# A change to a kernel

A Trainium2 kernel in Tile. Each change is traced through the code before it is run; then its result is given, and at the end why.

## The inputs

From the reference program:

~~~python
kernel_name = 'mk_prb_d1_jaxref_r8_73d949'
_drawn_inputs = setup_inputs
def setup_inputs(seed: int=0):
    np.random.seed(seed)
    _w = jnp.asarray
    def _L0_attn_setup():
        import jax, jax.numpy as jnp
        import numpy as np
        from math import sqrt
        ROPE_BASE = 6000.0
        def _rope_tables(seq_len, rope_dim, dtype):
            inv_freq = 1.0 / ROPE_BASE ** (jnp.arange(0, rope_dim, 2, dtype=jnp.float32) / rope_dim)
            t = jnp.arange(seq_len, dtype=jnp.float32)
            freqs = jnp.outer(t, inv_freq)
            emb = jnp.concatenate([freqs, freqs], axis=-1)
            return (jnp.cos(emb).astype(dtype), jnp.sin(emb).astype(dtype))
        def _rotate_half(x):
            x1, x2 = jnp.split(x, 2, axis=-1)
            return jnp.concatenate([-x2, x1], axis=-1)
        key = jax.random.key(seed)
        k1, k2, k3 = jax.random.split(key, 3)
        B, S, D = (2, 256, 128)
        H, DK = (16, 64)
        x = jax.random.normal(k1, (B, S, D), dtype=jnp.float32)
        W_qkv = jax.random.normal(k2, (3, H, DK, D), dtype=jnp.float32) * 0.02
        W_o = jax.random.normal(k3, (D, H * DK), dtype=jnp.float32) * 0.02
        return {'x': x, 'W_qkv': W_qkv, 'W_o': W_o}
    _L0_attn_in = _L0_attn_setup()
    def _L0_ffn_setup():
        import jax, jax.numpy as jnp
        import numpy as np
        TOP_K = 2
        key = jax.random.key(seed)
        ks = jax.random.split(key, 5)
        B, T, D, F, E = (2, 256, 128, 512, 8)
        x = jax.random.normal(ks[0], (B, T, D), dtype=jnp.float32)
        router_w = jax.random.normal(ks[1], (D, E + 1), dtype=jnp.float32) * 0.02
        router_b = jax.random.normal(ks[2], (E + 1,), dtype=jnp.float32) * 0.02
        w1 = jax.random.normal(ks[3], (E, D, F), dtype=jnp.float32) * 0.02
        w2 = jax.random.normal(ks[4], (E, F, D), dtype=jnp.float32) * 0.02
        return {'x': x, 'router_w': router_w, 'router_b': router_b, 'w1': w1, 'w2': w2}
    _L0_ffn_in = _L0_ffn_setup()
    _d = {'L0_attn_x': _L0_attn_in['x'], 'L0_attn_W_qkv': _L0_attn_in['W_qkv'], 'L0_attn_W_o': _L0_attn_in['W_o'], 'L0_ffn_router_w': _L0_ffn_in['router_w'], 'L0_ffn_router_b': _L0_ffn_in['router_b'], 'L0_ffn_w1': _L0_ffn_in['w1'], 'L0_ffn_w2': _L0_ffn_in['w2']}
    _x0 = _d['L0_attn_x']
    _d['L0_attn_x'] = jax.random.normal(jax.random.fold_in(jax.random.key(seed), 1), (32, 256, 128), dtype=_x0.dtype)
    del _x0
    return _d
def setup_inputs(seed=0):
    import zlib
    import numpy as np
    out = dict(_drawn_inputs(seed))
    spreads = {}
    factors = {'L0_ffn_router_b': 4.64,
     'L0_ffn_w1': 5.693,
     'L0_ffn_w2': 5.602,
     'L0_attn_W_qkv': 2.808,
     'L0_attn_W_o': 2.831}
    for name, (base, spread) in spreads.items():
        noise = np.random.default_rng([zlib.crc32(name.encode()), seed]).standard_normal(out[name].shape)
        drawn = base * np.exp(spread * noise) if base else spread * noise
        out[name] = jnp.asarray(drawn.astype(out[name].dtype))
    for name, factor in factors.items():
        out[name] = (out[name] * factor).astype(out[name].dtype)
    return out
~~~

## The kernel

This version passes the check below.

~~~python
import math
from contextlib import ExitStack
import numpy as np
import concourse.bass as bass
import concourse.tile as tile
from concourse import mybir
from concourse.masks import make_identity
from concourse._compat import with_exitstack
F32 = mybir.dt.float32
F32R = mybir.dt.float32r
BF16 = mybir.dt.bfloat16
I32 = mybir.dt.int32
U32 = mybir.dt.uint32
AF = mybir.ActivationFunctionType
ALU = mybir.AluOpType
AX = mybir.AxisListType
PSUM = bass.MemoryType.PSUM
DRAM = bass.MemoryType.DRAM
P = 128
SEQ = 256
D = 128
H = 16
DK = 64
FF = 512
E = 8
E1 = 9
GT = 512
BLK = 512
BIG = 1.0e30
ROPE_BASE = 6000.0
def n_blocks(ntok):
    return 2 * ntok // BLK + E
@with_exitstack
def tile_attention_moe(
    ctx: ExitStack,
    tc: tile.TileContext,
    x: bass.AP,
    wqk: bass.AP,
    wv: bass.AP,
    wo: bass.AP,
    rw: bass.AP,
    rb: bass.AP,
    w1: bass.AP,
    w2: bass.AP,
    rope: bass.AP,
    mask: bass.AP,
    tri: bass.AP,
    iota: bass.AP,
    out: bass.AP,
):
    nc = tc.nc
    NB_, S_, D_ = x.shape
    NTOK = NB_ * S_
    NT = NTOK // P
    NG = NTOK // GT
    NBLK = n_blocks(NTOK)
    NSLOT = NBLK * BLK
    NJ = NTOK // BLK
    xf = x.rearrange("b s d -> (b s) d")
    of = out.rearrange("b s d -> (b s) d")
    def grp(ap, g):
        return ap[g * GT : (g + 1) * GT, :].rearrange("(n p) d -> p n d", p=P)
    dram = ctx.enter_context(tc.tile_pool(name="dram", bufs=1, space=DRAM))
    dr3 = ctx.enter_context(tc.tile_pool(name="dr3", bufs=3, space=DRAM))
    cp = ctx.enter_context(tc.tile_pool(name="cp", bufs=1))
    p1 = ctx.enter_context(tc.tile_pool(name="p1", bufs=1))
    p2 = ctx.enter_context(tc.tile_pool(name="p2", bufs=2))
    p3 = ctx.enter_context(tc.tile_pool(name="p3", bufs=3))
    p4 = ctx.enter_context(tc.tile_pool(name="p4", bufs=4))
    p6 = ctx.enter_context(tc.tile_pool(name="p6", bufs=6))
    psA = ctx.enter_context(tc.tile_pool(name="psA", bufs=2, space=PSUM))
    psS = ctx.enter_context(tc.tile_pool(name="psS", bufs=2, space=PSUM))
    psT = ctx.enter_context(tc.tile_pool(name="psT", bufs=2, space=PSUM))
    psO = ctx.enter_context(tc.tile_pool(name="psO", bufs=1, space=PSUM))
    psY = ctx.enter_context(tc.tile_pool(name="psY", bufs=1, space=PSUM))
    xnd = dram.tile([NTOK, D], F32, name="xnd")
    xnt = dram.tile([NG, P, 2, GT], F32, name="xnt")
    accd = dram.tile([NTOK, D], F32, name="accd")
    xg = dram.tile([NSLOT + NTOK, D], F32, name="xg")
    wsc = dram.tile([E * P, 4 * FF], F32, name="wsc")
    eps = cp.tile([P, 1], F32, name="eps")
    nc.vector.memset(eps, 1e-5)
    warm = cp.tile([P, 1], F32, name="warm")
    nc.scalar.activation(warm, eps, AF.Sqrt)
    ident = cp.tile([P, P], F32, name="ident")
    make_identity(nc, ident)
    rope_sb = cp.tile([P, 2, SEQ], F32, name="rope_sb")
    mask_sb = cp.tile([P, 384], F32, name="mask_sb")
    cosb = rope_sb[:, 0:1, :].to_broadcast([P, 2, SEQ])
    sinb = rope_sb[:, 1:2, :].to_broadcast([P, 2, SEQ])
    def split(hi, lo, src):
        nc.scalar.copy(hi, src)
        nc.vector.tensor_tensor(out=lo, in0=src, in1=hi.bitcast(F32), op=ALU.subtract)
    def mm3(ps, ah, al, bh, bl, first=True, last=True):
        nc.tensor.matmul(ps, ah, bh, start=first, stop=False)
        nc.tensor.matmul(ps, ah, bl, start=False, stop=False)
        nc.tensor.matmul(ps, al, bh, start=False, stop=last)
    NQK = 2 * 2 * 4 * P
    wqk_h = cp.tile([P, NQK], F32R, name="wqk_h")
    wqk_l = cp.tile([P, NQK], F32R, name="wqk_l")
    wv_h = cp.tile([P, H * DK], F32R, name="wv_h")
    wv_l = cp.tile([P, H * DK], F32R, name="wv_l")
    wo_h = cp.tile([P, 8, P], F32R, name="wo_h")
    wo_l = cp.tile([P, 8, P], F32R, name="wo_l")
    rw_hl = cp.tile([P, 2, 16], F32R, name="rw_hl")
    def load_split(hi, lo, src):
        n = src.shape[1]
        t = p2.tile([P, 1024], F32, tag="wt", name="wtmp")
        nc.sync.dma_start(t[:, :n], src)
        for c in range(0, n, 512):
            d = slice(c, min(n, c + 512))
            split(hi[:, d], lo[:, d], t[:, d])
    def wqk_half(hq):
        c = slice(hq * 1024, (hq + 1) * 1024)
        load_split(wqk_h[:, c], wqk_l[:, c], wqk[:, c])
    rwt = cp.tile([P, 16], F32, name="rwt")
    rbb = cp.tile([P, E1], F32, name="rbb")
    def weights_rest():
        nc.vector.memset(rwt, 0.0)
        nc.sync.dma_start(rwt[:, :E1], rw)
        split(rw_hl[:, 0], rw_hl[:, 1], rwt)
        nc.sync.dma_start(rbb, rb.partition_broadcast(P))
        load_split(wo_h.rearrange("p a b -> p (a b)"), wo_l.rearrange("p a b -> p (a b)"), wo)
    tri_sb = cp.tile([P, P], BF16, name="tri_sb")
    ones_sb = cp.tile([P, P], BF16, name="ones_sb")
    NIO = iota.shape[1]
    iota_sb = cp.tile([P, NIO], F32, name="iota_sb")
    def route_constants():
        trit = p2.tile([P, P], F32, tag="trit", name="trit", bufs=1)
        nc.sync.dma_start(trit, tri)
        nc.vector.tensor_copy(tri_sb, trit)
        nc.vector.memset(ones_sb, 1.0)
        nc.sync.dma_start(iota_sb, iota)
    io_e = iota_sb[:, 0:E1]
    io_blk = iota_sb[:, 16 : 16 + NBLK]
    io_thr = iota_sb[:, 16 + NBLK : 16 + NBLK + NJ]
    io_p = iota_sb[:, NIO - 1 : NIO]
    io_tri = iota_sb[:, NIO - 65 : NIO - 1]
    rstd = cp.tile([P, NT], F32, name="rstd")
    mv = cp.tile([P, NT, 2], F32, name="mv")
    def load_x(g):
        xt = p3.tile([P, 4, D], F32, tag="xt", name="xt")
        nc.sync.dma_start(xt, grp(xf, g))
        return xt
    def moments(g, xt, i0, i1):
        bs = [p4.tile([P, 6], F32, tag="bs", name="bs") for _ in range(i0, i1)]
        for i in range(i0, i1):
            nc.vector.bn_stats(out=bs[i - i0], in_=xt[:, i, :])
        for i in range(i0, i1):
            nc.vector.bn_aggr(out=mv[:, g * 4 + i, :], in_=bs[i - i0])
    def spread(g0, g1):
        sl = slice(g0 * 4, g1 * 4)
        nc.scalar.activation(rstd[:, sl], mv[:, sl, 1], AF.Sqrt, bias=eps)
        nc.vector.reciprocal(rstd[:, sl], rstd[:, sl])
    lg = cp.tile([P, NT, E1], F32, name="lg")
    FIRST, MIDDLE, TURN, LAST = range(4)
    later = {}
    now = [0]
    def after(n, point, f):
        later.setdefault((now[0] + n, point), []).append(f)
    def run(point):
        q = later.pop((now[0], point), [])
        if point == TURN and len(q) > 1:
            later.setdefault((now[0] + 1, point), [])[:0] = q[1:]
            q = q[:1]
        for f in q:
            f()
    def norm(g, xt, xn, i0, i1):
        for i in range(i0, i1):
            t = g * 4 + i
            nc.vector.tensor_scalar(
                out=xn[:, i, :], in0=xt[:, i, :], scalar1=mv[:, t, 0:1], scalar2=rstd[:, t : t + 1],
                op0=ALU.subtract, op1=ALU.mult,
            )
        if i1 == 4:
            nc.sync.dma_start(grp(xnd, g), xn)
    def new_xn():
        return p2.tile([P, 4, D], F32, tag="xn", name="xn")
    def turn_x(xn):
        ps = psA.tile([P, GT], F32, tag="psA", name="ps_xt")
        for i in range(4):
            nc.tensor.transpose(ps[:, i * P : (i + 1) * P], xn[:, i, :], ident)
        return ps
    def keep_x(g, ps):
        hl = p2.tile([P, 2, GT], F32R, tag="xhl", name="xhl")
        split(hl[:, 0, :], hl[:, 1, :], ps)
        nc.sync.dma_start(xnt[g], hl.bitcast(F32))
        return hl
    def logits(hl):
        pl = psA.tile([P, 4, 128], F32, tag="psA", name="ps_lg")
        for i in range(4):
            t = slice(i * P, (i + 1) * P)
            nc.tensor.matmul(pl[:, i, 0:32], hl[:, 0, t], rw_hl.rearrange("p a b -> p (a b)"), start=True, stop=False)
            nc.tensor.matmul(pl[:, i, 0:16], hl[:, 1, t], rw_hl[:, 0], start=False, stop=True)
        return pl
    def keep_logits(g, pl):
        dst = lg[:, g * 4 : g * 4 + 4, :]
        nc.vector.tensor_tensor(out=dst, in0=pl[:, :, 0:E1], in1=rbb.unsqueeze(1).to_broadcast([P, 4, E1]), op=ALU.add)
        nc.vector.tensor_tensor(out=dst, in0=pl[:, :, 16 : 16 + E1], in1=dst, op=ALU.add)
    rope_engine = [nc.gpsimd]
    def proj_steps(g, hq, ready=None):
        st = {}
        def load():
            hl = ready
            if hl is None:
                hl = p2.tile([P, 2, GT], F32R, tag="xhl2", name="xhl2")
                nc.sync.dma_start(hl.bitcast(F32), xnt[g])
            st["hl"] = hl
            st["dq"] = dr3.tile([8, DK, 2, GT], F32, tag="dq", name="dq")
            st["r1"] = p2.tile([P, 2, GT], F32, tag="r1", name="r1")
            st["r2"] = p2.tile([P, 2, GT], F32, tag="r2", name="r2")
            st["n"] = p1.tile([P, 2, 2, GT], F32, tag="nn", name="nn")
            st["qk"] = []
            st["v"] = p2.tile([P, 4, 8 * DK], F32, tag="v", name="v")
        def wcols(q, k):
            c = ((hq * 2 + q) * 4 + k) * P
            return wqk_h[:, c : c + P], wqk_l[:, c : c + P]
        def rot(q, k):
            hl = st["hl"]
            wh, wl = wcols(q, k)
            ps = psA.tile([P, 2, SEQ], F32, tag="psA", name="ps_x")
            mm3(ps, wh, wl, hl[:, 0, :], hl[:, 1, :])
            a = p2.tile([P, 2, SEQ], F32, tag=f"ma{k}", name="ma", bufs=1)
            b = p2.tile([P, 2, SEQ], F32, tag=f"mb{k}", name="mb", bufs=1)
            nc.vector.tensor_tensor(out=a, in0=ps, in1=cosb, op=ALU.mult)
            nc.vector.tensor_tensor(out=b, in0=ps, in1=sinb, op=ALU.mult)
            st["x", k] = (a, b)
            if k == 0:
                return
            (x1c, x1s), (x2c, x2s) = st["x", 0], st["x", 1]
            v = lambda t: t[:, q, :].rearrange("p (a b) -> p a b", a=2)
            eng = rope_engine[0]
            eng.tensor_tensor(out=v(st["r1"]), in0=x1c, in1=x2s, op=ALU.subtract)
            eng.tensor_tensor(out=v(st["r2"]), in0=x2c, in1=x1s, op=ALU.add)
            if q == 1:
                dv = st["dq"].rearrange("h r a b -> h r (a b)")
                f = lambda t: t.rearrange("p a b -> p (a b)")
                nc.sync.dma_start(dv[:, 0:16, :], f(st["r1"]))
                nc.sync.dma_start(dv[:, 16:32, :], f(st["r2"]))
        def keep(k):
            hl = st["hl"]
            for q in range(2):
                wh, wl = wcols(q, 2 + k)
                ps = psA.tile([P, GT], F32, tag="psA", name="ps_n")
                mm3(ps, wh, wl, hl[:, 0, :], hl[:, 1, :])
                nc.scalar.copy(st["n"][:, k, q, :], ps)
            dv = st["dq"].rearrange("h r a b -> h r (a b)")
            nc.sync.dma_start(dv[4 * k : 4 * k + 4, 32:64, :], st["n"][:, k].rearrange("p a b -> p (a b)"))
            src = st["dq"].rearrange("(j w) r a b -> (w r) j a b", w=2)
            for j in (2 * k, 2 * k + 1):
                qk = p6.tile([P, 2, GT], F32, tag="qk", name="qk")
                nc.sync.dma_start(qk, src[:, j])
                st["qk"].append(qk)
        def val(i):
            hl = st["hl"]
            ps = psA.tile([P, 8 * DK], F32, tag="psA", name="ps_v")
            c = slice(hq * 8 * DK, (hq + 1) * 8 * DK)
            t = slice(i * P, (i + 1) * P)
            mm3(ps, hl[:, 0, t], hl[:, 1, t], wv_h[:, c], wv_l[:, c])
            nc.scalar.copy(st["v"][:, i, :], ps)
        steps = [
            lambda: (load(), rot(0, 0)), lambda: rot(0, 1), lambda: (rot(1, 0), val(0)), lambda: (rot(1, 1), val(1)),
            lambda: keep(0), lambda: keep(1), lambda: val(2), lambda: val(3),
        ]
        st["parts"] = load, rot, keep, val
        return st, steps
    G_MIX = 11 * NG // 16
    mixed = {}
    ysum = {}
    class Step:
        pass
    def scores(p):
        qk, t0 = p.st["qk"][p.j], p.b * SEQ
        s = [psS.tile([P, 384], F32, tag="psS", name="ps_s") for _ in range(2)]
        for c in range(2):
            for w in range(2):
                r = slice(w * DK, (w + 1) * DK)
                o = s[w][:, 0:P] if c == 0 else s[w][:, P:384]
                nc.tensor.matmul(
                    o, qk[r, 0, t0 + c * P : t0 + (c + 1) * P], qk[r, 1, t0 : t0 + (c + 1) * P],
                    start=True, stop=True,
                )
        p.s = s
        p.nm = p4.tile([P, 4], F32, tag="nm", name="nm")
        p.sm = p4.tile([P, 4], F32, tag="sm", name="sm")
        p.pr = [p6.tile([P, 384], F32, tag="pr", name="pr") for _ in range(2)]
    COLS = (slice(0, P), slice(P, 384))
    def exps(p, c):
        q = COLS[c]
        for w in range(2):
            k = slice(2 * w + c, 2 * w + c + 1)
            s = p.s[w][:, q]
            nc.vector.tensor_tensor_reduce(
                out=s, in0=s, in1=mask_sb[:, q], scale=-0.125, scalar=3.0e38,
                op0=ALU.add, op1=ALU.min, accum_out=p.nm[:, k],
            )
            nc.scalar.activation(p.pr[w][:, q], s, AF.Exp, bias=p.nm[:, k], scale=-1.0, accum_out=p.sm[:, k])
    def normalise(p, w):
        if w == 0:
            p.rs = p4.tile([P, 4], F32, tag="rs", name="rs")
            nc.vector.reciprocal(p.rs, p.sm)
        for c in range(2):
            e = p.pr[w][:, COLS[c]]
            k = slice(2 * w + c, 2 * w + c + 1)
            nc.vector.tensor_scalar(out=e, in0=e, scalar1=p.rs[:, k], scalar2=None, op0=ALU.mult)
    def flip(p):
        p.pt = []
        for w in range(2):
            pt = psT.tile([P, 384], F32, tag="psT", name="ps_t")
            for c in range(3):
                nc.tensor.transpose(pt[:, c * P : (c + 1) * P], p.pr[w][:, c * P : (c + 1) * P], ident)
            p.pt.append(pt)
    def keep_flip(p):
        p.et = []
        for w in range(2):
            et = p4.tile([P, 384], F32, tag="et", name="et")
            nc.scalar.copy(et, p.pt[w])
            p.et.append(et)
    def mix_in(p):
        st, j, b, t0 = p.st, p.j, p.b, p.b * SEQ
        if b == 0:
            st["o"] = psO.tile([P, GT], F32, tag="psO", name="ps_o")
        p.po = po = st["o"]
        v = st["v"]
        for c in range(2):
            for w in range(2):
                et = p.et[w]
                oo = po[w * DK : (w + 1) * DK, t0 : t0 + SEQ]
                hc = (2 * j + w) * DK
                if c == 0:
                    nc.tensor.matmul(oo, v[:, 2 * b, hc : hc + DK], et[:, 0:SEQ], start=True, stop=False)
                else:
                    nc.tensor.matmul(oo[:, P:], v[:, 2 * b + 1, hc : hc + DK], et[:, SEQ:], start=False, stop=True)
    def keep_high(p):
        p.oh = p2.tile([P, GT], F32R, tag="oh", name="oh")
        nc.scalar.copy(p.oh, p.po)
    def keep_low(p):
        p.ol = p2.tile([P, GT], F32R, tag="ol", name="ol")
        nc.vector.tensor_tensor(out=p.ol, in0=p.po, in1=p.oh.bitcast(F32), op=ALU.subtract)
        after(1, MIDDLE, lambda: project(p.g, p.hq * 4 + p.j, p.oh, p.ol))
    def project(g, c, oh, ol):
        if c == 0:
            ysum[g] = psY.tile([P, GT], F32, tag="psY", name="ps_y")
        mm3(ysum[g], wo_h[:, c, :], wo_l[:, c, :], oh, ol, first=c == 0, last=c == 7)
        if c == 7:
            after(1, FIRST, lambda: keep_y(g))
    def keep_y(g):
        ys = p2.tile([P, GT], F32, tag="ys", name="ys")
        nc.scalar.copy(ys, ysum.pop(g))
        xt = mixed.pop(g) if g >= G_MIX else load_x(g)
        after(1, TURN, lambda: finish(g, ys, xt))
    def finish(g, ys, xt):
        ps = psA.tile([P, 4, P], F32, tag="psA", name="ps_at")
        for i in range(4):
            nc.tensor.transpose(ps[:, i, :], ys[:, i * P : (i + 1) * P], ident)
        def done():
            nc.vector.tensor_tensor(out=xt, in0=xt, in1=ps, op=ALU.add)
            nc.sync.dma_start(grp(of if g >= G_MIX else accd, g), xt)
        after(1, FIRST, done)
    gate = cp.tile([P, NT, 2], F32, name="gate")
    slot = cp.tile([P, 2, NT], I32, name="slot")
    bidx = cp.tile([P, NBLK], I32, name="bidx")
    zero = cp.tile([P, D], F32, name="zero")
    def zero_step(i):
        def f():
            if i == 0:
                nc.vector.memset(zero, 0.0)
            ins = nc.sync.dma_start(
                xg[i * 8 * P : (i + 1) * 8 * P, :].rearrange("(n p) d -> p n d", p=P),
                zero.unsqueeze(1).to_broadcast([P, 8, D]),
            )
            tc.keep_in_program_order(ins)
        return f
    def expert_steps(e):
        st = {}
        def load():
            st["t"] = p2.tile([P, 2, FF], F32, tag="wt", name="ewt")
            nc.sync.dma_start(st["t"][:, 0, :], w1[e])
            nc.sync.dma_start(st["t"][:, 1, :], w2[e])
            st["hl"] = p2.tile([P, 2, 2, FF], F32R, tag="wt", name="ehl")
            after(2, LAST, lambda: half(0))
            after(3, LAST, lambda: half(1))
        def half(i):
            hl = st["hl"]
            nc.scalar.copy(hl[:, 0, i], st["t"][:, i])
            nc.gpsimd.tensor_tensor(
                out=hl[:, 1, i], in0=st["t"][:, i], in1=hl[:, 0, i].bitcast(F32), op=ALU.subtract
            )
            if i == 1:
                nc.sync.dma_start(wsc[e * P : (e + 1) * P, :], hl.bitcast(F32).rearrange("p a b c -> p (a b c)"))
        return [load, None, None]
    rt = {}
    def route_softmax(g0, g1):
        n = (g1 - g0) * 4
        sl = slice(g0 * 4, g1 * 4)
        B3 = [P, n, E1]
        lv = lg[:, sl, :]
        r = p2.tile([P, NT], F32, tag="r_a", name="r_a")
        nc.vector.tensor_reduce(out=r[:, :n], in_=lv, axis=AX.X, op=ALU.max)
        nc.vector.tensor_tensor(out=lv, in0=lv, in1=r[:, :n].unsqueeze(2).to_broadcast(B3), op=ALU.subtract)
        nc.scalar.activation(lv, lv, AF.Exp)
        def second():
            q = p2.tile([P, NT], F32, tag="r_a", name="r_b")
            nc.vector.tensor_reduce(out=q[:, :n], in_=lv, axis=AX.X, op=ALU.add)
            nc.vector.reciprocal(q[:, :n], q[:, :n])
            nc.vector.tensor_tensor(out=lv, in0=lv, in1=q[:, :n].unsqueeze(2).to_broadcast(B3), op=ALU.mult)
        after(1, LAST, second)
    tix = cp.tile([P, 2, NT], F32, name="tix")
    def route_top(g):
        tv = p2.tile([P, 4, 8], F32, tag="r_tv", name="r_tv")
        ti = p2.tile([P, 4, 8], U32, tag="r_ti", name="r_ti")
        for i in range(4):
            pv = lg[:, g * 4 + i, :]
            nc.vector.max(out=tv[:, i, :], in_=pv)
            nc.vector.max_index(out=ti[:, i, :], in_max=tv[:, i, :], in_values=pv)
        sl = slice(g * 4, g * 4 + 4)
        nc.vector.tensor_copy(gate[:, sl, :], tv[:, :, 0:2])
        nc.vector.tensor_copy(tix[:, :, sl], ti[:, :, 0:2].rearrange("p a b -> p b a"))
    def route_steps():
        B3 = [P, NT, E1]
        n3 = NT * E1
        ns = {}
        def view(k, i):
            return ns["big"][k][:, i * n3 : (i + 1) * n3].rearrange("p (a b) -> p a b", b=E1)
        def s0():
            ns["big"] = [p2.tile([P, 4 * FF], F32, tag="wt", name="r_big") for _ in range(2)]
            ns["oh"] = oh = [view(0, 1), view(0, 2)]
            for c in range(2):
                nc.vector.tensor_tensor(
                    out=oh[c], in0=tix[:, c, :].unsqueeze(2).to_broadcast(B3),
                    in1=io_e.unsqueeze(1).to_broadcast(B3), op=ALU.is_equal,
                )
        def s1():
            oh = ns["oh"]
            ns["m"] = p1.tile(B3, BF16, tag="r_m", name="r_m")
            nc.vector.tensor_tensor(out=ns["m"], in0=oh[0], in1=oh[1], op=ALU.add)
        HT = min(32, NT)
        def count(dst, lhs):
            def f():
                for a in range(0, NT, HT):
                    ps = psA.tile([P, HT, E1], F32, tag="psA", name="ps_r")
                    nc.tensor.matmul(ps, lhs, ns["m"][:, a : a + HT, :], start=True, stop=True)
                    nc.vector.tensor_copy(view(*dst)[:, a : a + HT, :], ps)
            return f
        def scan(k, i):
            def f():
                cur = ns.get("cur", view(0, 0))
                nxt = view(1, 1 + i)
                nc.vector.tensor_copy(nxt[:, 0:k, :], cur[:, 0:k, :])
                nc.vector.tensor_tensor(out=nxt[:, k:, :], in0=cur[:, k:, :], in1=cur[:, : NT - k, :], op=ALU.add)
                ns["cur"] = nxt
            return f
        def s2():
            pre, cur, tot = view(1, 0), ns["cur"], view(0, 0)
            nc.vector.tensor_tensor(out=pre, in0=pre, in1=cur, op=ALU.add)
            nc.vector.tensor_tensor(out=pre, in0=pre, in1=tot, op=ALU.subtract)
        def s3():
            cnt = ns["cur"][:, NT - 1, 0:E]
            cmp_ = p1.tile([P, E, NJ], F32, tag="r_cmp", name="r_cmp")
            nc.vector.tensor_tensor(
                out=cmp_, in0=cnt.unsqueeze(2).to_broadcast([P, E, NJ]),
                in1=io_thr.unsqueeze(1).to_broadcast([P, E, NJ]), op=ALU.is_gt,
            )
            nb = p1.tile([P, E], F32, tag="r_nb", name="r_nb")
            nc.vector.tensor_reduce(out=nb, in_=cmp_, axis=AX.X, op=ALU.add)
            c2 = p1.tile([P, E, E], F32, tag="r_c2", name="r_c2")
            nc.vector.tensor_tensor(
                out=c2, in0=nb.unsqueeze(1).to_broadcast([P, E, E]),
                in1=io_tri.rearrange("p (a b) -> p a b", a=E), op=ALU.mult,
            )
            beg = p1.tile([P, E], F32, tag="r_beg", name="r_beg")
            end = p1.tile([P, E], F32, tag="r_end", name="r_end")
            nc.vector.tensor_reduce(out=beg, in_=c2, axis=AX.X, op=ALU.add)
            nc.vector.tensor_tensor(out=end, in0=beg, in1=nb, op=ALU.add)
            base = p1.tile([P, E1], F32, tag="r_base", name="r_base")
            nc.vector.memset(base, float(NSLOT))
            nc.vector.tensor_scalar(out=base[:, 0:E], in0=beg, scalar1=float(BLK), scalar2=None, op0=ALU.mult)
            ns["base"], ns["end"] = base, end
        def s4():
            pre = view(1, 0)
            nc.vector.tensor_tensor(out=pre, in0=pre, in1=ns["base"].unsqueeze(1).to_broadcast(B3), op=ALU.add)
        def s5(c):
            def f():
                oh = ns["oh"][c]
                t0 = p2.tile([P, NT], F32, tag="r_a", name="r_t0")
                nc.vector.tensor_tensor(out=oh, in0=oh, in1=view(1, 0), op=ALU.mult)
                nc.vector.tensor_reduce(out=t0, in_=oh, axis=AX.X, op=ALU.add)
                nc.vector.tensor_copy(slot[:, c, :], t0)
            return f
        def s6():
            be = ns["big"][0][:, 3 * n3 : 3 * n3 + NBLK * E].rearrange("p (a b) -> p a b", b=E)
            nc.vector.tensor_tensor(
                out=be, in0=io_blk.unsqueeze(2).to_broadcast([P, NBLK, E]),
                in1=ns["end"].unsqueeze(1).to_broadcast([P, NBLK, E]), op=ALU.is_ge,
            )
            ej = p1.tile([P, NBLK], F32, tag="r_ej", name="r_ej")
            nc.vector.tensor_reduce(out=ej, in_=be, axis=AX.X, op=ALU.add)
            nc.vector.tensor_scalar(out=ej, in0=ej, scalar1=float(E - 1), scalar2=float(P), op0=ALU.min, op1=ALU.mult)
            nc.vector.tensor_scalar(out=ej, in0=ej, scalar1=io_p, scalar2=None, op0=ALU.add)
            nc.vector.tensor_copy(bidx, ej)
        out_ = [s0, s1, count((1, 0), tri_sb), count((0, 0), ones_sb)]
        k, i = 1, 0
        while k < NT:
            out_.append(scan(k, i))
            k, i = 2 * k, 1 - i
        return out_ + [s2, s3, s4, s5(0), s5(1), s6]
    scattered = []
    row_dep = mybir.DependencyInfo(mybir.DependencyClass.Sync, mybir.DependencyReason.DATA)
    def scatter_steps(g):
        box = {}
        def load():
            box["xn"] = p2.tile([P, 4, D], F32, tag=("xb", "hg")[g % 2], name="xn_g")
            tc.keep_in_program_order(nc.gpsimd.dma_start(box["xn"], grp(xnd, g)))
        def one(i):
            t = g * 4 + i
            for c in range(2):
                ins = nc.gpsimd.indirect_dma_start(
                    out=xg[:, :], out_offset=bass.IndirectOffsetOnAxis(ap=slot[:, c, t : t + 1], axis=0),
                    in_=box["xn"][:, i, :], in_offset=None,
                )
                tc.declare_no_dep(ins.ins, group="scatter", reason="every row of xg is written once")
                tc.add_to_no_dep_group("scatter", ins.ins)
                scattered.append(ins.ins.name)
                tc.keep_in_program_order(ins)
        return load, [lambda i=i: one(i) for i in range(4)]
    def moe():
        wts, xbs, hls, hhs, pys = {}, {}, {}, {}, {}
        def fetch(j):
            wt = p2.tile([P, 2, 2, FF], F32R, tag=("wt", "wt", "v")[j % 3], name="wt")
            wts[j] = wt
            nc.gpsimd.indirect_dma_start(
                out=wt.bitcast(F32).rearrange("p a b c -> p (a b c)"), out_offset=None, in_=wsc[:, :],
                in_offset=bass.IndirectOffsetOnAxis(ap=bidx[:, j : j + 1], axis=0),
            )
        def fetch_x(j):
            xb = p2.tile([P, 4, D], F32, tag="xb", name="xb")
            eng = nc.gpsimd if j < 2 else nc.sync
            ins = eng.dma_start(xb, xg[j * BLK : (j + 1) * BLK, :].rearrange("(n p) d -> p n d", p=P))
            if j < 2:
                tc.keep_in_program_order(ins)
            xbs[j] = xb
            for name in scattered:
                tc.add_manual_dep(ins.ins, name, row_dep, reason="rows of every scatter")
        def turn(j):
            xb = xbs.pop(j)
            ps = psT.tile([P, BLK], F32, tag="psT", name="ps_xb")
            for i in range(4):
                nc.tensor.transpose(ps[:, i * P : (i + 1) * P], xb[:, i, :], ident)
            hl = p2.tile([P, 2, BLK], F32R, tag="xhl", name="xbl")
            split(hl[:, 0], hl[:, 1], ps)
            hls[j] = hl
        def front(j, f):
            wt, hl = wts[j], hls[j]
            fc = slice(f * P, (f + 1) * P)
            pool, tag = ((psA, "psA"), (psS, "psS"))[f % 2]
            ph = pool.tile([P, BLK], F32, tag=tag, name="ps_h")
            mm3(ph, wt[:, 0, 0, fc], wt[:, 1, 0, fc], hl[:, 0, :], hl[:, 1, :])
            hg = p2.tile([P, BLK], F32, tag="hg", name="hg")
            nc.scalar.activation(hg, ph, AF.Gelu)
            hh = p6.tile([P, 2, BLK], F32R, tag="qk", name="hh")
            nc.vector.tensor_copy(hh[:, 0], hg)
            nc.vector.tensor_tensor(out=hh[:, 1], in0=hg, in1=hh[:, 0].bitcast(F32), op=ALU.subtract)
            hhs[j, f] = hh
        def back(j, f):
            wt, hh = wts[j], hhs.pop((j, f))
            fc = slice(f * P, (f + 1) * P)
            if f == 0:
                pool, tag = ((psO, "psO"), (psY, "psY"))[j % 2]
                pys[j] = pool.tile([P, BLK], F32, tag=tag, name="ps_my")
            mm3(pys[j], wt[:, 0, 1, fc], wt[:, 1, 1, fc], hh[:, 0], hh[:, 1], first=f == 0, last=f == 3)
            if f == 3:
                ys = p2.tile([P, BLK], F32, tag="ys", name="mys")
                nc.scalar.copy(ys, pys.pop(j))
                pys[j] = ys
        def store(j):
            ys = pys.pop(j)
            pt = psT.tile([P, 4, P], F32, tag="psT", name="ps_yt")
            for i in range(4):
                nc.tensor.transpose(pt[:, i, :], ys[:, i * P : (i + 1) * P], ident)
            yt = p2.tile([P, 4, D], F32, tag="oh", name="yt")
            nc.scalar.copy(yt, pt)
            nc.sync.dma_start(xg[j * BLK : (j + 1) * BLK, :].rearrange("(n p) d -> p n d", p=P), yt)
        LAG = 3
        last = 4 * NBLK + LAG + 3
        def start():
            fetch(0)
            fetch(1)
            fetch_x(0)
            fetch_x(1)
        def step(i):
            if i == 0:
                turn(0)
            if i == 1:
                fetch(2)
            j, f = divmod(i, 4)
            if j < NBLK:
                if f == 1 and j + 2 < NBLK:
                    fetch_x(j + 2)
                if f == 1 and j + 1 < NBLK:
                    turn(j + 1)
                front(j, f)
            k = i - LAG
            if 0 <= k < 4 * NBLK:
                back(*divmod(k, 4))
                if k % 4 == 3 and k // 4 + 3 < NBLK:
                    fetch(k // 4 + 3)
            k -= 2
            if k >= 0 and k % 4 == 3:
                store(k // 4)
        return start, [lambda i=i: step(i) for i in range(last)]
    def combine_steps(g):
        box = {}
        def one(i):
            if i == 0:
                box["ac"] = p3.tile([P, 4, D], F32, tag="xt", name="xt")
                nc.sync.dma_start(box["ac"], grp(xf if g >= G_MIX else accd, g))
            if i % 2 == 0:
                box[i // 2] = p2.tile([P, 2, 2, D], F32, tag=("xb", "hg")[i // 2], name="yy")
            t = g * 4 + i
            for c in range(2):
                ins = nc.gpsimd.indirect_dma_start(
                    out=box[i // 2][:, i % 2, c, :], out_offset=None, in_=xg[:, :],
                    in_offset=bass.IndirectOffsetOnAxis(ap=slot[:, c, t : t + 1], axis=0),
                )
        def add(i):
            ac, yy = box["ac"], box[i // 2]
            t = g * 4 + i
            for c in range(2):
                ins = nc.vector.scalar_tensor_tensor(
                    out=ac[:, i, :], in0=yy[:, i % 2, c, :], scalar=gate[:, t, c : c + 1], in1=ac[:, i, :],
                    op0=ALU.mult, op1=ALU.add,
                )
                tc.keep_in_program_order(ins)
            if i == 3 and g >= G_MIX:
                mixed[g] = ac
            elif i == 3:
                nc.sync.dma_start(grp(of, g), ac)
        return [lambda i=i: one(i) for i in range(4)], [lambda i=i: add(i) for i in range(4)]
    AHEAD = 3
    LATEK = 1
    PLACE = 1
    units = [(g, hq) for g in range(NG) for hq in range(2)]
    sts, todo = {}, []
    with tc.manual_schedule(engines={mybir.EngineType.PE}):
        x0 = load_x(0)
        moments(0, x0, 0, 4)
        spread(0, 1)
        wqk_half(0)
        nc.sync.dma_start(rope_sb, rope)
        xn0 = new_xn()
        norm(0, x0, xn0, 0, 4)
        hl0 = keep_x(0, turn_x(xn0))
        sts[0], steps = proj_steps(*units[0], ready=hl0)
        load, rot, keep, val = sts[0]["parts"]
        load()
        rot(0, 0)
        rot(0, 1)
        load_split(wv_h, wv_l, wv)
        rot(1, 0)
        rot(1, 1)
        keep(0)
        keep(1)
        wqk_half(1)
        val(0)
        val(1)
        val(2)
        val(3)
        nc.sync.dma_start(mask_sb, mask)
        sts[1], todo = proj_steps(*units[1], ready=hl0)
        weights_rest()
        keep_logits(0, logits(hl0))
        for f in todo[:AHEAD]:
            f()
        todo = todo[AHEAD:]
        for g in (1, 2):
            moments(g, load_x(g), 0, 4)
        spread(1, 3)
    ctx.enter_context(
        tc.manual_schedule(engines={mybir.EngineType.PE, mybir.EngineType.Activation})
    )
    flow = []
    for u, (g, hq) in enumerate(units):
        for j in range(4):
            for b in range(2):
                p = Step()
                p.u, p.g, p.hq, p.j, p.b = u, g, hq, j, b
                flow.append(p)
    NF = len(flow)
    MID = G_MIX * 16
    flow[MID:MID] = [None] * 3
    def moments_flow(g):
        xt = load_x(g)
        after(2, LAST, lambda: moments(g, xt, 0, 2))
        after(3, LAST, lambda: moments(g, xt, 2, 4))
    def norm_flow(g):
        xt, xn = load_x(g), new_xn()
        def turn():
            ps = turn_x(xn)
            after(1, FIRST, lambda: keep(ps))
        def keep(ps):
            hl = keep_x(g, ps)
            after(1, TURN, lambda: route(hl))
        def route(hl):
            pl = logits(hl)
            after(1, FIRST, lambda: keep_logits(g, pl))
        after(2, LAST, lambda: norm(g, xt, xn, 0, 2))
        after(3, LAST, lambda: norm(g, xt, xn, 2, 4))
        after(4, TURN, turn)
    def at(i):
        return flow[i] if 0 <= i < len(flow) else None
    def tick(i):
        p0, p1_, p2_, p3_ = at(i), at(i - 1), at(i - 2), at(i - 3)
        pair = p3_ is not None and p3_.b == 1
        run(FIRST)
        if pair:
            keep_high(p3_)
        if p2_:
            keep_flip(p2_)
        if p1_:
            normalise(p1_, 0)
        if p0:
            p0.st = sts[p0.u]
            scores(p0)
        if pair:
            keep_low(p3_)
        if p0:
            exps(p0, 0)
        if p1_:
            normalise(p1_, 1)
        if p0:
            exps(p0, 1)
        run(MIDDLE)
        if todo:
            todo.pop(0)()
        if p2_:
            mix_in(p2_)
        if p1_:
            flip(p1_)
        run(TURN)
        run(LAST)
    early = []
    bounds = [1, 3, 6, 10, NG]
    for a, b in zip(bounds, bounds[1:]):
        if a > 1:
            for g in range(a, b):
                early += [lambda g=g: moments_flow(g), None]
            early += [None, None, None]
            early.append(lambda a=a, b=b: spread(a, b))
        for g in range(a, b):
            early += [lambda g=g: norm_flow(g), None]
    early += [None] * 6 + [lambda: route_softmax(0, NG // 2), None, lambda: route_softmax(NG // 2, NG), None, None]
    tops = [lambda g=g: route_top(g) for g in range(NG)]
    early += tops + route_steps()
    rows, loads = [], []
    for g in range(NG):
        load, ones = scatter_steps(g)
        loads.append(load)
        rows += ones
    nrow = 0
    side = sum([expert_steps(e) for e in range(E)], []) + [route_constants] + [zero_step(i) for i in range((NSLOT + NTOK) // P // 8)]
    late, addq = [], []
    order = list(range(G_MIX))
    for n, g in enumerate(range(G_MIX, NG)):
        order.insert(PLACE + 3 * n, g)
    for g in order:
        fetches, adds = combine_steps(g)
        late += fetches
        addq += adds
    nlate, nadd = 0, 0
    LAGC = 5
    RATE = 1
    ROPE = 8
    HEAD, TAIL = (0, 0, 2), 6
    SIDE0 = 20
    i = 0
    while i < len(flow) + 3 or later:
        now[0] = i
        if i == MID:
            while nrow < len(rows):
                if nrow % 4 == 3 and loads:
                    loads.pop(0)()
                rows[nrow]()
                nrow += 1
            start, steps = moe()
            start()
        if i == MID + 3:
            while later:
                for point in range(4):
                    run(point)
                steps.pop(0)()
                now[0] += 1
            now[0] = i
            while len(steps) > TAIL:
                steps.pop(0)()
        m = i if i < MID else max(MID, i - 3)
        u, k = divmod(m, 8)
        if i == MID + 3 + ROPE:
            rope_engine[0] = nc.gpsimd
        if k == 0 and 0 < u < len(units) - 1 and not MID <= i < MID + 3:
            sts[u + 1], todo = proj_steps(*units[u + 1])
        tick(i)
        if MID <= i < MID + 3:
            for _ in range(HEAD[i - MID]):
                steps.pop(0)()
        elif i >= MID + 3:
            while steps:
                steps.pop(0)()
        if i < MID and side and i >= SIDE0 and (i % 2 == 0 or i % 4 == 1):
            f = side.pop(0)
            if f:
                f()
        if i < MID:
            if early:
                f = early.pop(0)
                if f:
                    f()
                if not early:
                    rope_engine[0] = nc.vector
                    assert not side
                    for f in loads[:3]:
                        f()
                    loads = loads[3:]
            elif k >= 2:
                for _ in range(RATE):
                    if nrow < len(rows):
                        if nrow % 4 == 3 and loads:
                            loads.pop(0)()
                        rows[nrow]()
                        nrow += 1
        elif i >= MID + 3:
            if k >= LATEK and nlate < len(late):
                late[nlate]()
                nlate += 1
            if nadd < nlate and (nlate - nadd > LAGC or nlate == len(late)):
                addq[nadd]()
                nadd += 1
        i += 1
    while nadd < len(addq):
        if nlate < len(late):
            late[nlate]()
            nlate += 1
        addq[nadd]()
        nadd += 1
_INS = ["x", "wqk", "wv", "wo", "rw", "rb", "w1", "w2", "rope", "mask", "tri", "iota"]
def constants(ntok):
    inv = (1.0 / np.float32(ROPE_BASE) ** (np.arange(0, 32, 2, dtype=np.float32) / np.float32(32))).astype(np.float32)
    ang = np.outer(np.arange(SEQ, dtype=np.float32), inv).astype(np.float32)
    rope = np.stack([np.cos(ang), np.sin(ang)]).astype(np.float32)
    rope = np.ascontiguousarray(np.tile(rope.transpose(2, 0, 1), (8, 1, 1)))
    dm = np.triu(np.full((P, P), -BIG, np.float32), 1)
    mask = np.concatenate([dm, np.zeros((P, P), np.float32), dm], axis=1)
    tri = np.triu(np.ones((P, P), np.float32), 1)
    nblk, nj = n_blocks(ntok), ntok // BLK
    row = np.zeros(16 + nblk + nj + 65, np.float32)
    row[:E1] = np.arange(E1)
    row[16 : 16 + nblk] = np.arange(nblk)
    row[16 + nblk : 16 + nblk + nj] = np.arange(nj) * BLK
    row[16 + nblk + nj : -1] = np.tril(np.ones((E, E), np.float32), -1).ravel()
    iota = np.tile(row, (P, 1)).astype(np.float32)
    iota[:, -1] = np.arange(P)
    return {"rope": rope, "mask": mask, "tri": tri, "iota": iota}
def layout(L0_attn_x, L0_attn_W_qkv, L0_attn_W_o, L0_ffn_router_w, L0_ffn_router_b, L0_ffn_w1, L0_ffn_w2):
    w = np.asarray(L0_attn_W_qkv)
    qk = w[:2].reshape(2, 2, 8, DK, D)
    parts = [qk[:, :, :, 0:16], qk[:, :, :, 16:32], qk[:, :, 0:4, 32:64], qk[:, :, 4:8, 32:64]]
    qk = np.stack([p.reshape(2, 2, P, D) for p in parts], axis=2)
    wqk = qk.transpose(1, 0, 2, 3, 4).reshape(2 * 2 * 4 * P, D).T
    wv = w[2].reshape(H * DK, D).T
    wo = np.asarray(L0_attn_W_o).T.reshape(8, P, D).transpose(1, 0, 2).reshape(P, 8 * D)
    w2 = np.asarray(L0_ffn_w2).reshape(E, 4, P, D).transpose(0, 2, 1, 3).reshape(E, P, 4 * D)
    d = {
        "x": L0_attn_x, "wqk": wqk, "wv": wv, "wo": wo, "rw": L0_ffn_router_w, "rb": L0_ffn_router_b,
        "w1": L0_ffn_w1, "w2": w2,
    }
    d = {k: np.ascontiguousarray(v) for k, v in d.items()}
    d.update(constants(L0_attn_x.shape[0] * L0_attn_x.shape[1]))
    return d
def kernel(**inputs):
    import concourse.bacc as bacc
    from concourse.bass_utils import run_bass_kernel_spmd
    data = layout(**inputs)
    nc = bacc.Bacc("TRN2", target_bir_lowering=False, num_devices=1)
    arrays, args = {}, []
    for name in _INS:
        a = data[name]
        arrays[f"in_{name}"] = a
        args.append(nc.dram_tensor(f"in_{name}", a.shape, mybir.dt.from_np(a.dtype), kind="ExternalInput").ap())
    shape = data["x"].shape
    args.append(nc.dram_tensor("out_0", shape, F32, kind="ExternalOutput").ap())
    with tile.TileContext(nc) as tc:
        tile_attention_moe(tc, *args)
    r = run_bass_kernel_spmd(nc, [arrays], core_ids=[0])
    return r.results[0]["out_0"]
~~~

## The check

Each version is built for the chip and then run in the instruction-level simulator with its race detector on. The run must end, and the outputs must be finite and agree with the reference within bounds. A version can fail by a data race, a semaphore race, a deadlock, NaN or inf, wrong values, a read of memory that it has not written, or a refusal by the build. The simulator fills memory that was never written with NaN and refuses most reads of bytes that still belong to an earlier tile. Tile gives a tile its slot at its first write; tiles of one tag take their slots in the order in which the code first writes them, while other ready work may be reordered; a deadlock over slots is found when the kernel is built. The race detector takes semaphore waits and drains, with what follows from them, as order. Queue order serves between TensorE's matmuls and transposes, except in the row-tile case below; on another engine it does not order a compute instruction's write after an earlier compute instruction's read, whatever the distance. It also counts as data races, when nothing orders them, two engines on one PSUM bank and 32-partition quadrant, reads included; two matmuls from different row tiles of one tiling mode into one bank and quadrant; and two Pool instructions in which different Q7 cores both read or both write the same 16 partitions, the cores being counted from each operand's start partition. A wait on an engine's compute instruction covers its earlier compute instructions. Most reads of SBUF or PSUM bytes last written under another tensor's name are refused, padding included.

## Change 1, to the kernel above

~~~diff
--- before.py
+++ after.py
@@ -29,7 +29,7 @@
 BIG = 1.0e30
 ROPE_BASE = 6000.0
 def n_blocks(ntok):
-    return 2 * ntok // BLK + E
+    return 2 * ntok // BLK + E - 1
 @with_exitstack
 def tile_attention_moe(
     ctx: ExitStack,
@@ -55,6 +55,7 @@
     NG = NTOK // GT
     NBLK = n_blocks(NTOK)
     NSLOT = NBLK * BLK
+    NROW = NSLOT + NTOK
     NJ = NTOK // BLK
     xf = x.rearrange("b s d -> (b s) d")
     of = out.rearrange("b s d -> (b s) d")
@@ -76,7 +77,7 @@
     xnd = dram.tile([NTOK, D], F32, name="xnd")
     xnt = dram.tile([NG, P, 2, GT], F32, name="xnt")
     accd = dram.tile([NTOK, D], F32, name="accd")
-    xg = dram.tile([NSLOT + NTOK, D], F32, name="xg")
+    xg = dram.tile([NROW, D], F32, name="xg")
     wsc = dram.tile([E * P, 4 * FF], F32, name="wsc")
     eps = cp.tile([P, 1], F32, name="eps")
     nc.vector.memset(eps, 1e-5)
@@ -262,7 +263,6 @@
             lambda: (load(), rot(0, 0)), lambda: rot(0, 1), lambda: (rot(1, 0), val(0)), lambda: (rot(1, 1), val(1)),
             lambda: keep(0), lambda: keep(1), lambda: val(2), lambda: val(3),
         ]
-        st["parts"] = load, rot, keep, val
         return st, steps
     G_MIX = 11 * NG // 16
     mixed = {}
@@ -360,14 +360,16 @@
     gate = cp.tile([P, NT, 2], F32, name="gate")
     slot = cp.tile([P, 2, NT], I32, name="slot")
     bidx = cp.tile([P, NBLK], I32, name="bidx")
+    used = cp.tile([P, 1], I32, name="used")
     zero = cp.tile([P, D], F32, name="zero")
     def zero_step(i):
         def f():
             if i == 0:
                 nc.vector.memset(zero, 0.0)
+            n = min(8, NROW // P - i * 8)
             ins = nc.sync.dma_start(
-                xg[i * 8 * P : (i + 1) * 8 * P, :].rearrange("(n p) d -> p n d", p=P),
-                zero.unsqueeze(1).to_broadcast([P, 8, D]),
+                xg[i * 8 * P : (i * 8 + n) * P, :].rearrange("(n p) d -> p n d", p=P),
+                zero.unsqueeze(1).to_broadcast([P, n, D]),
             )
             tc.keep_in_program_order(ins)
         return f
@@ -498,6 +500,7 @@
             nc.vector.tensor_scalar(out=ej, in0=ej, scalar1=float(E - 1), scalar2=float(P), op0=ALU.min, op1=ALU.mult)
             nc.vector.tensor_scalar(out=ej, in0=ej, scalar1=io_p, scalar2=None, op0=ALU.add)
             nc.vector.tensor_copy(bidx, ej)
+            nc.vector.tensor_copy(used, ns["end"][:, E - 1 : E])
         out_ = [s0, s1, count((1, 0), tri_sb), count((0, 0), ones_sb)]
         k, i = 1, 0
         while k < NT:
@@ -523,20 +526,20 @@
                 scattered.append(ins.ins.name)
                 tc.keep_in_program_order(ins)
         return load, [lambda i=i: one(i) for i in range(4)]
-    def moe():
+    def moe(j0, j1, rare=False):
         wts, xbs, hls, hhs, pys = {}, {}, {}, {}, {}
         def fetch(j):
-            wt = p2.tile([P, 2, 2, FF], F32R, tag=("wt", "wt", "v")[j % 3], name="wt")
+            wt = p2.tile([P, 2, 2, FF], F32R, tag="v" if rare else ("wt", "wt", "v")[j % 3], name="wt")
             wts[j] = wt
             nc.gpsimd.indirect_dma_start(
                 out=wt.bitcast(F32).rearrange("p a b c -> p (a b c)"), out_offset=None, in_=wsc[:, :],
                 in_offset=bass.IndirectOffsetOnAxis(ap=bidx[:, j : j + 1], axis=0),
             )
         def fetch_x(j):
-            xb = p2.tile([P, 4, D], F32, tag="xb", name="xb")
-            eng = nc.gpsimd if j < 2 else nc.sync
+            xb = p2.tile([P, 4, D], F32, tag="xn" if rare else "xb", name="xb")
+            eng = nc.gpsimd if j < 2 or rare else nc.sync
             ins = eng.dma_start(xb, xg[j * BLK : (j + 1) * BLK, :].rearrange("(n p) d -> p n d", p=P))
-            if j < 2:
+            if j < 2 or rare:
                 tc.keep_in_program_order(ins)
             xbs[j] = xb
             for name in scattered:
@@ -581,32 +584,44 @@
             nc.scalar.copy(yt, pt)
             nc.sync.dma_start(xg[j * BLK : (j + 1) * BLK, :].rearrange("(n p) d -> p n d", p=P), yt)
         LAG = 3
-        last = 4 * NBLK + LAG + 3
+        last = 4 * (j1 - j0) + LAG + 3
         def start():
-            fetch(0)
-            fetch(1)
-            fetch_x(0)
-            fetch_x(1)
+            fetch(j0)
+            fetch(j0 + 1)
+            fetch_x(j0)
+            fetch_x(j0 + 1)
         def step(i):
             if i == 0:
-                turn(0)
+                turn(j0)
             if i == 1:
-                fetch(2)
-            j, f = divmod(i, 4)
-            if j < NBLK:
-                if f == 1 and j + 2 < NBLK:
+                fetch(j0 + 2)
+            j, f = j0 + i // 4, i % 4
+            if j < j1:
+                if f == 1 and j + 2 < j1:
                     fetch_x(j + 2)
-                if f == 1 and j + 1 < NBLK:
+                if f == 1 and j + 1 < j1:
                     turn(j + 1)
                 front(j, f)
             k = i - LAG
-            if 0 <= k < 4 * NBLK:
-                back(*divmod(k, 4))
-                if k % 4 == 3 and k // 4 + 3 < NBLK:
-                    fetch(k // 4 + 3)
+            if 0 <= k < 4 * (j1 - j0):
+                back(j0 + k // 4, k % 4)
+                if k % 4 == 3 and j0 + k // 4 + 3 < j1:
+                    fetch(j0 + k // 4 + 3)
             k -= 2
             if k >= 0 and k % 4 == 3:
-                store(k // 4)
+                store(j0 + k // 4)
+        def alone(j):
+            fetch(j)
+            fetch_x(j)
+            turn(j)
+            for f in range(4):
+                front(j, f)
+                if f:
+                    back(j, f - 1)
+            back(j, 3)
+            store(j)
+        if rare:
+            return None, [lambda j=j: alone(j) for j in range(j0, j1)]
         return start, [lambda i=i: step(i) for i in range(last)]
     def combine_steps(g):
         box = {}
@@ -636,7 +651,7 @@
             elif i == 3:
                 nc.sync.dma_start(grp(of, g), ac)
         return [lambda i=i: one(i) for i in range(4)], [lambda i=i: add(i) for i in range(4)]
-    AHEAD = 3
+    AHEAD = 4
     LATEK = 1
     PLACE = 1
     units = [(g, hq) for g in range(NG) for hq in range(2)]
@@ -651,21 +666,14 @@
         norm(0, x0, xn0, 0, 4)
         hl0 = keep_x(0, turn_x(xn0))
         sts[0], steps = proj_steps(*units[0], ready=hl0)
-        load, rot, keep, val = sts[0]["parts"]
-        load()
-        rot(0, 0)
-        rot(0, 1)
+        steps[0]()
+        steps[1]()
         load_split(wv_h, wv_l, wv)
-        rot(1, 0)
-        rot(1, 1)
-        keep(0)
-        keep(1)
+        steps[2]()
+        nc.sync.dma_start(mask_sb, mask)
+        for f in steps[3:]:
+            f()
         wqk_half(1)
-        val(0)
-        val(1)
-        val(2)
-        val(3)
-        nc.sync.dma_start(mask_sb, mask)
         sts[1], todo = proj_steps(*units[1], ready=hl0)
         weights_rest()
         keep_logits(0, logits(hl0))
@@ -757,7 +765,7 @@
         loads.append(load)
         rows += ones
     nrow = 0
-    side = sum([expert_steps(e) for e in range(E)], []) + [route_constants] + [zero_step(i) for i in range((NSLOT + NTOK) // P // 8)]
+    side = sum([expert_steps(e) for e in range(E)], []) + [route_constants] + [zero_step(i) for i in range(-(-NROW // P // 8))]
     late, addq = [], []
     order = list(range(G_MIX))
     for n, g in enumerate(range(G_MIX, NG)):
@@ -769,8 +777,9 @@
     nlate, nadd = 0, 0
     LAGC = 5
     RATE = 1
+    NMAIN = NTOK * 2 // BLK + 2
     ROPE = 8
-    HEAD, TAIL = (0, 0, 2), 6
+    HEAD, TAIL = (0, 0, 2), 0
     SIDE0 = 20
     i = 0
     while i < len(flow) + 3 or later:
@@ -781,7 +790,7 @@
                     loads.pop(0)()
                 rows[nrow]()
                 nrow += 1
-            start, steps = moe()
+            start, steps = moe(0, NMAIN)
             start()
         if i == MID + 3:
             while later:
@@ -792,6 +801,11 @@
             now[0] = i
             while len(steps) > TAIL:
                 steps.pop(0)()
+            number = nc.values_load(used[0:1, 0:1], min_val=0, max_val=NBLK)
+            with tc.If(number > NMAIN):
+                _, body = moe(NMAIN, NBLK, rare=True)
+                for f in body:
+                    f()
         m = i if i < MID else max(MID, i - 3)
         u, k = divmod(m, 8)
         if i == MID + 3 + ROPE:
~~~

### Trace

1. The hunks, in order.
- `n_blocks` drops by one: NBLK 40 → 39, NSLOT 19968; `bidx` and the `iota` width follow.
- `NROW` = 19968 + 8192 = 28160 rows of `xg`.
- `st["parts"]` is removed.
- New `used` [P,1] I32; `zero_step` clips its last chunk.
- `s6` writes `used` from `end[:, 7]`.
- `moe(j0, j1, rare)`: rare blocks use tags "v" and "xn" and the gpsimd queue; indices shift by j0; `alone(j)` is new.
- AHEAD 4; the prologue runs `steps` in list order; `wqk_half(1)` comes after all of unit 0.
- The `side` zero count is rounded up.
- NMAIN = 16384/512 + 2 = 34; TAIL 0; `values_load(used)` and `tc.If(number > 34)` around blocks 34..38.

2. Are 39 blocks enough? The sum of ceil(cnt_e/512) over 8 experts, with sum cnt ≤ 16384, is at most 32 + 7 = 39, since the sum of (cnt+511)/512 is below 40. Null-expert slots start at NSLOT and hold at most 8192 rows, so they stay below NROW. `used` ≤ 39 = `max_val`. `constants` calls the same `n_blocks`, so `io_blk` and `io_thr` keep matching offsets.

3. Zeroing. `-(-NROW // P // 8)`: -28160//128 = -220, -220//8 = -28, giving 28 steps. Step 0 covers rows 0..1023; step 27 has n = min(8, 220-216) = 4, rows 27648..28159. All rows are written. `side` holds 24+1+28 = 53 entries against 53 + 0 earlier: 28672/1024 = 28, the same length, so `assert not side` is met as before.

4. Prologue. `val(0)` sits in steps[2], after `load_split(wv_h, wv_l, wv)`. `wcols` with hq=0 reads columns 0..1023, written by `wqk_half(0)`. Unit 1 reads columns 1024..2047 after `wqk_half(1)`. Tag "wt" (2 slots): wv, then wqk half 1, then wo, each freed by its splits. With AHEAD 4, `todo` keeps keep(0), keep(1), val(2), val(3) for ticks 0..3. Tag "qk" has 6 slots; unit 0 holds 4, and keep(0) at tick 0 takes the last 2. keep(1) at tick 1 runs after `scores` of j=0,b=1 in the same tick, which frees slot j=0. Its second tile needs j=1's slot, last read by `scores` at tick 3. PE is manually ordered, so does PE wait on that load? It is a DMA; its reader is unit 1's scores at tick 14. Later `nc.sync` DMAs could queue behind it, but scores at ticks 2 and 3 need only unit 0's tiles, loaded already, and psS slots freed by `exps`. No cycle forms.

5. Main loop, j0=0, j1=34: last = 142. Step 1 does fetch(2); fetch(k//4+3) runs up to 33. back(33,3) is at i=138, store(33) at k=135 after the subtraction, i=140. All 142 steps are popped before the If, since TAIL is 0.

6. Which tiles are live across the If? MID = 11·16 = 176, which is u=22. Unit 22 was set up at i=168, and its 8 steps ran in ticks 168..175. At i=179 unit 22 holds "v" (1 of 2 slots; unit 21's is freed at mix_in, tick 177), four "qk" tiles, and its scores come after the If. The body must fit in what remains.
- "v": wts[j%3==2] up to j=32 are read by back(32) and released; one slot is free. Rare blocks run one at a time, so fetch(35) waits for back(34,3). One slot suffices.
- "qk": 2 free slots. `alone` writes hh(0), hh(1), then back(0) frees hh(0), then front(2) writes hh(2). Two are enough, and PE order front(2) after back(0) fits.
- "xn": last used by `norm_flow`, free. "xhl", "hg", "ys", "oh", psT: all users are main-loop steps written before the If.
- psO/psY: keep_low of the last pair is at tick 178, project(10,7) at now=179, then keep_y, finish, done all drain in `while later` before the If. Both banks are free.
No slot cycle appears.

7. `used`. It is written in `s6` (VectorE, F32→I32 copy, whole numbers) during `early`, long before tick 179. The read is `used[0:1, 0:1]`; `end` comes from the all-ones matmul, so every partition agrees. The code of `values_load` is not printed; its ordering after the write is a plain tile read-after-write.

8. Is the branch taken? Router bias has standard deviation about 0.093, and logits x·w about sqrt(128)·0.02 = 0.23. The null expert takes about 1/9 of 16384, leaving about 14560 rows, 28.4 blocks, plus about 4 blocks of rounding: roughly 32 or 33. Either outcome is possible when the null bias is low. If skipped, every slot is below 34·512, all stored by the main loop; combine reads only those rows and the null rows.

9. Null rows: the scatter writes xn into null slots, and combine adds gate·xn. The diff leaves this path as written, only NSLOT moves, and `base` is memset from `float(NSLOT)`.

10. The rare body's access to `xg`. fetch_x(34..38) reads rows 17408..19967, zeroed or scattered, so finite; unused blocks have `ej` clipped to 7 by `ALU.min`. The scatters are `declare_no_dep` within the group, and the manual dependency `tc.add_manual_dep(ins.ins, name, row_dep)` now runs from an instruction inside the If to 128 names outside it. Whether the builder accepts a cross-block edge is not printed. For order, fetch_x(0) already waited on every scatter, and turn(0) and all later main work follow it; the If is scheduled as a unit after them. The gpsimd queue waited on the scatter semaphores at fetch_x(0) and issues the rare loads later, so the order holds even without the edge.

11. Stores inside the If against combine gathers after it: `store` writes `xg[j*BLK:...]` on the sync queue; `late[0]` first runs at k ≥ 1, i=180, reading `xg[:, :]`, a tracked read-after-write on the tile. Tiles allocated inside the branch reuse slots of outer tiles; after the branch, unit 23's "v" tile (load at i=179) is written before it is read, so a skipped body leaves no stale read.

12. Removed block: the 6 tail steps after tick 179 move before it. `while steps` then finds an empty list. No wait is lost; they are tile dependencies. `used` takes 32 bytes, while "xn" and "v" keep their sizes: wt is 2·2·512·4 = 8192 B, equal to v's 4·512·4.

13. Weighing. Indices, counts, zeroing and slot budgets all close on printed lines. The riskiest new access is the rare `fetch_x` read of `xg` after the no-dep scatters, closed by the `add_manual_dep` line and the earlier wait at fetch_x(0). What remains open is the builder's handling of the If inside `manual_schedule`, which the printed lines do not show. The forecast is a pass.

Verdict before the run: it passes the check (chance of passing: 62 in 100).

### Result

The version deadlocked.

~~~text
DeadlockException: Deadlock detected!
Tile xhl2_15555 (needed by I-15556, InstDMACopy from kernel.py::208) is waiting for a slot of tag 'xhl2' (without tag= or offset=, a tile's tag is its name) of pool 'p2' (bufs=2); all of that tag's slots are held by xhl2_14573, xhl2_15044.
Tile xt_15456 (needed by I-15457, InstDMACopy from kernel.py::631) is waiting for a slot of tag 'xt' (without tag= or offset=, a tile's tag is its name) of pool 'p3' (bufs=3); all of that tag's slots are held by xt_14630, xt_14888, xt_15191.
Tile wt_14190 (needed by I-14189, BassTileConditionalBlock from kernel.py::805) is waiting for a slot of tag 'v' of pool 'p2' (bufs=2); only 1 of that tag's slots is held (by v_11096), but this control-flow block can't start until as many are free as its body uses.
If the tiles on a line above must be live at the same time, raise bufs= for their tag or give some of them another tag.
  line 904, in kernel: with tile.TileContext(nc) as tc:
~~~

## Trying a fix

The third line says that the conditional block is waiting for slots of tag 'v' for wt_14190: one of two is held, by v_11096, and the block cannot start until as many are free as its body uses. With `tag="v" if rare`, five rare weight tiles share 'v', so the body evidently counts both slots. v_11096 is likely unit 22's values, loaded in ticks 168 to 175 and last read by `mix_in` after the If. PE keeps program order, so that read waits behind the block: a cycle. The 'xhl2' and 'xt' lines are likely its consequences. `hh` repeats the slip in 'qk', where unit 22 holds four of six slots. The body needs tags with nothing live across the If; "wt", "r1" and "r2" are such tags and already large enough.

~~~diff
--- before.py
+++ after.py
@@ -530,5 +530,5 @@
         wts, xbs, hls, hhs, pys = {}, {}, {}, {}, {}
         def fetch(j):
-            wt = p2.tile([P, 2, 2, FF], F32R, tag="v" if rare else ("wt", "wt", "v")[j % 3], name="wt")
+            wt = p2.tile([P, 2, 2, FF], F32R, tag="wt" if rare else ("wt", "wt", "v")[j % 3], name="wt")
             wts[j] = wt
             nc.gpsimd.indirect_dma_start(
@@ -561,5 +561,6 @@
             hg = p2.tile([P, BLK], F32, tag="hg", name="hg")
             nc.scalar.activation(hg, ph, AF.Gelu)
-            hh = p6.tile([P, 2, BLK], F32R, tag="qk", name="hh")
+            pool, tag = (p2, ("r1", "r2")[f % 2]) if rare else (p6, "qk")
+            hh = pool.tile([P, 2, BLK], F32R, tag=tag, name="hh")
             nc.vector.tensor_copy(hh[:, 0], hg)
             nc.vector.tensor_tensor(out=hh[:, 1], in0=hg, in1=hh[:, 0].bitcast(F32), op=ALU.subtract)
~~~

Main blocks 31 and 33 finish with "wt" before the If, and unit 22's "r1" and "r2" are read out by DMAs before it. Unit 23 writes those two tags only afterwards, so every slot the body counts can come free. Sizes match: 8192 bytes for "wt", 4096 for `hh`, so no space is added. What remains is what the deadlock hid: the builder's scheduling of the If body, its edges to the scatters, and the race check. A pass is likelier than not. Chance of passing: 72 in 100.

The patched version passed the check.

The build now ends and the outputs agree, so the patch cures the fault and keeps the 39 blocks and the rare branch; it was not run on a chip. The moves to "wt" and to "r1" and "r2" ran together, so that of `hh` is not proven necessary. The run does not show whether the branch was taken. With the patch `hh` has four slots in the rare body, two of "r1" and two of "r2"; "qk" has six, of which unit 22 holds four there.

## Why change 1 failed

The rule comes from the message: a conditional block cannot start until as many slots of a tag are free as its body uses, though `alone` needs one `wt` at a time.

Before the change no block stood there. Each tile took its slot at its first write and `fetch(k // 4 + 3)` followed `back`, so every third main block could live on the one free slot of "v".

On a chip. The build stops while the instructions are being ordered, so no program exists and nothing reaches a chip.

The trace in hindsight. Step 6 stood on the spot and closed it wrongly: "Rare blocks run one at a time, so fetch(35) waits for back(34,3). One slot suffices." It had correctly found that unit 22 holds one of two "v" slots and that its scores come after the If. It then assumed, unchecked, that a conditional block can start with fewer slots free than its body uses, since its tiles take them one by one. Step 10 itself called the If "scheduled as a unit", and that was never applied to slots. Five "v" tiles in the body against bufs=2, with a holder releasable only after the block, were enough to leave the question open and lower the forecast.

"Two are enough" for "qk" (20 `hh` tiles in the body) rests on the same assumption and is likely false too, though no run tested it alone. Step 6 also says of "xhl", "hg", "ys", "oh" and psT that "all users are main-loop steps written before the If", which is false: `combine_steps` uses "hg" and `keep_high` uses "oh" after it, though no tile of either is live across it. "No slot cycle appears" is false, and so is step 13's claim that the slot budgets "all close on printed lines". Step 13 ranked the `xg` read as riskiest instead. The counts in steps 2, 3 and 5 hold on recount.

To carry over. When a change puts tile allocations inside a `tc.If`, list each tag the body uses and check whether any tile of that tag is written before the block and read after it; if so, count the slots it leaves free against those the body uses. The block waits at entry until as many slots are free as its body uses, so with bufs=2 and one slot held by a tile that the body does not use, one free slot does not serve a body that rotates several tiles through the tag.
